# A change to a kernel

A Trainium2 kernel in raw Bass. Each change is traced through the code before it is run; then its result is given, and at the end why.

## The kernel

This version passes the check below. Parts that the changes do not touch are left out, as marked.

~~~python
import math
from contextlib import ExitStack
import concourse.bass as bass
from concourse import mybir
def audio_tower(nc, t, out):
    f32 = mybir.dt.float32
    f32r = mybir.dt.float32r
    ALU = mybir.AluOpType
    ACT = mybir.ActivationFunctionType
    AX = mybir.AxisListType.X
    B, L, D = out.shape
    CB = 4
    NCH = B // CB
    NP = NCH // 2
    CT = CB * L
    TOK = B * L
    G = L + 1
    NS = 16
    NE = 6
# ... lines 20 to 27 stand in the diff
    NPART = 11
    LG0 = 400
# ... lines 30 to 33 left out
    SCALE = float(D // HEADS) ** -0.5
# ... lines 35 to 37 left out
    names = [("tok_b", 1), ("ln_gamma", 1), ("ln_beta", 1), ("D_b", 1), ("D_scale", 1),
             ("recall_b", 1), ("ffn_gamma", 1), ("qkv_b", 3), ("A_log", NS), ("B_b", NS),
             ("C_b", NS), ("b1", 2 * NE), ("delta_b", 1), ("gate_b", 1)]
# ... lines 41 to 45 left out
    with ctx:
        def sb(name, shape, dt=f32):
            return ctx.enter_context(nc.sbuf_tensor("s_" + name, shape, dt))
        def sem(name):
            return ctx.enter_context(nc.semaphore(name))
        xfm = sb("xfm", [128, TOK])
        xnfm = sb("xnfm", [128, TOK])
        H = sb("H", [L, B, D])
        cols = sb("cols", [128, NCOL])
        rows = sb("rows", [128, 4, D])
        ident = sb("ident", [128, 128])
        wprep = sb("wprep", [128, 6, 128])
# ... lines 58 to 84 left out
        psum = ctx.enter_context(nc.psum_tensor("psum", [128, 8, 512], f32))
# ... lines 86 to 94 left out
        def take(*shape, parts=128):
            n = 1
            for s in shape:
                n *= s
            view = R[0:parts, taken[0]:taken[0] + n]
            taken[0] += n
            assert taken[0] <= R_COLS
            if len(shape) > 1:
                ax = "abcd"[:len(shape)]
                view = view.rearrange("p (" + " ".join(ax) + ") -> p " + " ".join(ax),
                                      **{x: s for x, s in zip(ax, shape)})
            return view
        def bank(b, parts=128, n=CT):
            return psum[0:parts, b, 0:n]
# ... lines 109 to 119 left out
        def wait_apart(eng, s, value):
            eng.wait_ge(s, value)
            if not isinstance(value, int):
                eng.sem_inc(apart, 1)
        class Tally:
            def __init__(self, eng, s):
                self.eng, self.sem, self.base, self.n = eng, s, 0, 0
            def add(self, ins):
                self.n += 1
                return ins.then_inc(self.sem, 1)
            def wait(self, apart=False):
                (wait_apart(self.eng, self.sem, self.base + self.n) if apart
                 else self.eng.wait_ge(self.sem, self.base + self.n))
# ... lines 133 to 139 left out
        def stage_end(eng, k):
            eng.drain().then_inc(stage_done, 1)
            eng.wait_ge(stage_done, 4 * (k - 2))
        def fm(tile, c):
            return tile[:, bass.ds(c * CT, CT)]
        def seqs(tile, c):
            return tile[:, bass.ds(c * CB, CB), :]
        def col(name, k=0):
            return cols[:, at[name] + k:at[name] + k + 1]
# ... lines 149 to 157 left out
        def norm_stats(dve, nm, step, src, u, two=False):
# ... lines 159 to 191 left out
        def norm_second(act, nm, u, c, keep=None):
# ... lines 193 to 195 left out
            for j in range(CB):
                dst = xs1[:, u, j, :]
                if keep is not None:
                    dst = keep[:, bass.ds(c * CB + j, 1), :].rearrange("p a d -> p (a d)")
# ... lines 200 to 212 left out
        def norm_copies(act, nm, u, c, banks, scale=None, bias=None, dst=xfm, hi=None):
            for w in range(nm.n):
# ... lines 215 to 220 left out
                else:
                    act.activation(fm(hi, c), bank(b), ACT.Identity, scale=scale, bias=bias)
                    ins = act.activation(fm(xnfm, c), bank(b), ACT.Identity, scale=scale, bias=bias)
# ... lines 224 to 227 left out
        y_fm = take(2, CT)
# ... lines 229 to 250 left out
        ea = take(TOK)
        ra = take(2, TOK)
# ... lines 253 to 262 stand in the diff
        part = sb("part", [128, 2, NH])
        mean = sb("mean", [128, 2])
        skip_b = sb("skip_b", [128, 1])
# ... lines 266 to 275 left out
        last_read, y_summed = sem("last_read"), sem("y_summed")
        fresh()
        Y = xnfm
        sig = take(2, CT)
        cF = take(2, CT)
        lgx = take(2, CT)
# ... lines 282 to 293 left out
        r1 = take(B, parts=L)
        r2 = take(B, parts=L)
        r3 = take(B, parts=L)
# ... lines 297 to 304 left out
        before = take(L, parts=L)
# ... lines 306 to 323 left out
        tile_e = sb("tile_e", [1, NTILE], mybir.dt.int32)
# ... lines 325 to 346 left out
        fresh()
        hid = take(2, HT, TS)
# ... lines 349 to 355 stand in the diff
        w_proj = take(D)
        sel = take(K, 2 * HEADS)
# ... lines 358 to 367 stand in the diff
        ones4 = take(D, parts=CB)
        assert d_end <= W_AT and taken[0] == W_AT + W_COLS
        fresh()
        qkv = take(2, 3, CT)
        prod = take(K, CT)
        S_fm = take(CT, parts=OH)
        P_tm = take(2, CB, OH, parts=L)
        P_hi, P_lo = (x[0:OH, 2 * CT:4 * CT].rearrange("p (u t) -> p u t", u=2) for x in (xn_hi, xn_lo))
        spread_r = xn_hi[0:OH, 4 * CT:4 * CT + K * D].rearrange("p (o d) -> p o d", o=K)
        spread_ready, P_hi_ready = sem("spread_ready"), sem("P_hi_ready")
        pv = take(2, CT)
        pv_t = take(2, CT)
        mx = take(2, CB, HEADS, parts=L)
        sm = take(2, CB, HEADS, parts=L)
# ... lines 382 to 384 left out
        qkv_mm, qkv_ready = sem("qkv_mm"), sem("qkv_ready")
        prod_r, S_mm, S_ready = sem("at_prod"), sem("S_mm"), sem("S_ready")
        ST_ready, sub_done, exp_done, P_ready = sem("ST_ready"), sem("sub_done"), sem("exp_done"), sem("P_ready")
        PT_ready, P_fm_ready = sem("PT_ready"), sem("P_fm_ready")
# ... lines 389 to 394 stand in the diff
        srep = take(CB)
        z = take(8, 16, parts=CB)
# ... lines 397 to 401 left out
        ewp = take(NE, NPART, parts=CB)
        ewr = take(NE, parts=CB)
        ewd = take(NE, CB, parts=CB)
        ew = take(NE, CB)
# ... lines 406 to 411 left out
        srep_ready, lgt_mm, rt_max, rt_exp = sem("srep_ready"), sem("lgt_mm"), sem("rt_max"), sem("rt_exp")
        wc_ready, wcT_mm, wcT_ready = sem("wc_ready"), sem("wcT_mm"), sem("wcT_ready")
# ... lines 414 to 428 stand in the diff
        @block.sync
        def _(sp):
# ... lines 431 to 442 left out
            sp.dma_start(smallw[:, 0:NE + NPART], t["smallw"]).then_inc(wload, 16)
# ... lines 444 to 460 left out
            sp.wait_ge(last_read, NH)
            for dst, name in ((token, "token"), (before, "before"), (first_n, "first_n"),
                              (rest, "rest"), (sign, "sign"), (thr, "thr"), (tile_no, "tile_no"),
                              (tile_at, "tile_at"), (tile_rest, "tile_rest")):
                sp.dma_start(dst, t[name]).then_inc(rt_const, 16)
            sp.wait_ge(skip_mm, NH)
            sp.dma_start(w2, t["w2"]).then_inc(w2_ready, 16)
# ... lines 468 to 474 stand in the diff
            x_at = [sp.alloc_register("x_at0"), sp.alloc_register("x_at1")]
# ... lines 476 to 498 left out
            for c in range(NCH):
                if c >= 2:
                    sp.wait_ge(og_ready[c % 2], 16 * (c // 2))
                sp.dma_start(seqs(OG, c), y_rows[c * CT:(c + 1) * CT].rearrange("(b l) d -> l b d", l=L))\
# ... lines 503 to 519 left out
        def _(pool):
# ... lines 521 to 591 left out
            for n in range(NTILE):
                pool.wait_ge(id_ready, 2 + n + 1)
                pool.wait_ge(ot_ready, n + 3)
                pool.indirect_dma_start(y_rows, bass.IndirectOffsetOnAxis(ap=ids[:, n:n + 1], axis=0),
# ... lines 596 to 599 left out
            def add_expert(f, e):
                if not 0 <= f < NCH:
# ... lines 602 to 611 stand in the diff
                u = 1 - c % 2
                pool.wait_ge(nE.var_ready, c + 1)
# ... lines 614 to 622 left out
            def projection_bias(c):
                pool.wait_ge(nE.xs_ready, c + 1)
                h = seqs(H, c)
                pool.tensor_tensor(h, h, rows[0:L, 2:3, :].to_broadcast([L, CB, D]), ALU.add).then_inc(bias_added, 1)
# ... lines 627 to 636 left out
                        after_second()
            step.add(pool.memset(euler, math.e))
# ... lines 639 to 645 stand in the diff
                    rstd_e(c + 1)
                add_expert(c - 2, 0)
                add_expert(c - 2, 1)
                if 1 <= c <= NCH:
                    rstd_f(c - 1)
# ... lines 651 to 656 stand in the diff
                    second_share(c - 1)
            stage_end(pool, 5)
        @block.scalar
        def _(act):
# ... lines 661 to 665 left out
            act.sem_inc(y_fm_ready, 2)
            act.sem_inc(nA.xT_free, 2)
            def load_table(func, k):
                act.activation(unused[:, k:k + 1], ident[:, 0:1], func)
            def bias_copy(c):
# ... lines 671 to 673 left out
                act.activation(y_fm[:, u], bank(u), ACT.Identity, bias=col("tok_b"), scale=1.0)\
                    .then_inc(y_fm_ready, 1)
            def embed_norm(c):
# ... lines 677 to 680 left out
                for j in range(CB):
                    ins = act.activation(yn[:, u, j, :], bank_tm(2 + u)[:, j, :], ACT.Identity,
                                         scale=rstd0[:, u, j:j + 1], bias=nmr0[:, u, j:j + 1])
                ins.then_inc(yT_free, 1)
            def softplus(c):
                d = dl[:, 1 + c * CT:1 + c * CT + CT]
# ... lines 687 to 689 left out
                act.activation(d, d, ACT.Ln, bias=1.0, scale=1.0).then_inc(delta_act, 1)
            def weights_hi(i, s):
                act.wait_ge(wBC_ready, 16 * i + 16)
                act.activation(w_hi[:, s], wBC[:, :, :, :], ACT.Copy).then_inc(w_hi_ready, 1)
# ... lines 694 to 701 left out
            act.sem_inc(nA.xs1_ready, 2)
# ... lines 703 to 723 left out
            act.sem_inc(bc_free, NH)
# ... lines 725 to 752 left out
            def silus(i, us=(0, 1), first=False):
                for u in us:
                    n = i * 2 + u
                    act.wait_ge(prod_ready, n + 1)
                    for h in range(NH):
                        wait_apart(act, bc_mm, n * 2 * NH + h + 1)
                        act.activation(group(bufB, u, h), psum[:, h * HB:(h + 1) * HB, 0:CT], ACT.Silu,
                                       bias=cols[:, bass.ds(n + at["B_b"], 1)], scale=1.0,
# ... lines 761 to 763 left out
                    for h in range(NH):
                        wait_apart(act, bc_mm, n * 2 * NH + NH + h + 1)
                        act.activation(group(bufC, u, h), psum[:, h * HB:(h + 1) * HB, 0:CT], ACT.Silu,
                                       bias=cols[:, bass.ds(n + at["C_b"], 1)], scale=1.0).then_inc(bc_free, 1)
# ... lines 768 to 791 left out
            act.sem_inc(nC.xT_free, 2)
# ... lines 793 to 802 left out
            act.sem_inc(nC.xs1_ready, 2)
# ... lines 804 to 817 left out
            act.sem_inc(hid_ready, 2)
            act.sem_inc(ot_ready, 2)
# ... lines 820 to 824 left out
            def rows_out(t, u, stored=None):
# ... lines 826 to 828 left out
                act.activation(ot[:, u], psum[:, 6 + u, 0:D], ACT.Copy).then_inc(ot_ready, 1)
# ... lines 830 to 842 left out
            act.sem_inc(nE.xT_free, 2)
            act.mul(qb, col("qkv_b"), SCALE).then_inc(qb_ready, 1)
            act.wait_ge(qb_ready, 1)
            def normed_e(c):
# ... lines 847 to 849 left out
                for j in range(CB):
                    ins = act.activation(xs[:, u, j, :], H[:, c * CB + j, :], ACT.Identity,
                                         scale=rstd[:, u, j:j + 1], bias=nmr[:, u, j:j + 1])
# ... lines 853 to 855 left out
            act.sem_inc(nF.xT_free, 2)
            act.sem_inc(f_free, 2)
            def gelus(f, lo, hi):
                if not 0 <= f < NCH:
# ... lines 860 to 872 stand in the diff
                    act.activation(qkv[:, c % 2, k], bank(b), ACT.Identity,
                                   bias=qb if k == 0 else col("qkv_b", k),
                                   scale=SCALE if k == 0 else 1.0).then_inc(qkv_ready, 1)
            def scores_out(c):
                act.wait_ge(S_mm, 4 * (c + 1))
                act.activation(S_fm, bank(3, OH), ACT.Copy).then_inc(S_ready, 1)
            def exponential(c):
# ... lines 880 to 884 left out
                load_table(ACT.Gelu, 1)
            def shares_out(c):
                act.wait_ge(PT_ready, c + 1)
                act.activation(P_hi[:, c % 2], bank(3, OH), ACT.Copy).then_inc(P_hi_ready, 1)
            for c in range(NCH + 2):
                if c < NCH:
                    qkv_out(c)
                if c == 0:
# ... lines 893 to 911 stand in the diff
            step = Tally(dve, dve_step)
            dve.wait_ge(wload, N_PREP)
            dve.wait_ge(cols_ready, 16)
            step.add(dve.tensor_tensor(w_D[:, :], wprep[:, 0, :], rows[:, 3, :], ALU.mult))
            step.add(dve.tensor_tensor(skip_b[:, 0:1], col("D_b"), col("D_scale"), ALU.mult))
# ... lines 917 to 928 left out
            def row(k):
                return rows[0:L, k:k + 1, :].to_broadcast([L, CB, D])
# ... lines 931 to 977 left out
            def memory_bias():
                dve.wait_ge(prep_mm, 2)
                step.add(dve.tensor_copy(w_mem[:, :], psum[:, 7, 0:D]))
                dve.tensor_tensor(mem_b[:, :], psum[:, 7, D:D + 1], col("recall_b"), ALU.add).then_inc(prep_read, 1)
# ... lines 982 to 1010 left out
            dve.sem_inc(th_free, 2)
            dve.sem_inc(ea_free, 1)
            dve.sem_inc(ra_free, 2)
            dve.sem_inc(prod_ready, 2)
# ... lines 1015 to 1037 left out
            def last_read_out():
# ... lines 1039 to 1041 left out
                for h in range(NH):
                    a, b = h * HB * CT, (h + 1) * HB * CT
                    dve.scalar_tensor_tensor(bufC[:, 1, a:b], bufB[:, 1, a:b], A_c[:, n:n + 1], bufC[:, 1, a:b],
                                             ALU.mult, ALU.mult).then_inc(last_read, 1)
# ... lines 1046 to 1082 left out
            dve.wait_ge(last_read, NH)
            dve.sem_inc(hm_free, 2)
            dve.sem_inc(cT_free, 2)
            dve.sem_inc(lg_free, 2)
            def memory_read(c):
# ... lines 1088 to 1094 left out
                dve.sem_inc(hm_free, 1)
                dve.tensor_tensor(cF[:, u], cF[:, u], fm(Y, c), ALU.add).then_inc(cF_ready, 1)
            def stream_sum(c):
# ... lines 1098 to 1102 left out
                dve.sem_inc(cT_free, 1)
# ... lines 1104 to 1119 left out
            def choose(i):
# ... lines 1121 to 1127 left out
                dve.sem_inc(lg_free, 2)
# ... lines 1129 to 1138 left out
            def place(i):
# ... lines 1140 to 1148 left out
                dve.tensor_copy(slot[0:L, bass.ds(i * BP, BP)], r2[:, 0:BP]).then_inc(slot_ready, 1)
# ... lines 1150 to 1154 left out
            dve.sem_inc(ones_ready, 1)
# ... lines 1156 to 1191 left out
            dve.tensor_tensor(lg, lg, by_seq(r1, B), ALU.subtract).then_inc(rt_a, 1)
# ... lines 1193 to 1199 left out
            step.add(dve.reciprocal(r4, r2))
            step.wait()
            tt(r1, r1, r4, ALU.mult)
            tt(r3, r3, r4, ALU.mult)
            tt(r3, r3, r1, ALU.add)
            step.add(dve.tensor_scalar(r3, r3, 1e-9, None, ALU.add))
            step.wait()
            step.add(dve.reciprocal(r3, r3))
            step.wait()
            tt(gate[:, :], r1, r3, ALU.mult)
            stage_end(dve, 3)
            dve.sem_inc(id_ready, 2)
            def tile_in(t, u):
# ... lines 1213 to 1215 left out
                dve.tensor_scalar(xeT[:, u], psum[:, u, 0:TS], col("ffn_gamma"), None, ALU.mult).then_inc(xeT_ready, 1)
# ... lines 1217 to 1227 left out
                step.wait()
                norm_stats(dve, nE, step, seqs(H, c), 1 - c % 2)
# ... lines 1230 to 1237 stand in the diff
            def per_head(x):
                return x.rearrange("p j (h o) -> p j h o", o=1).to_broadcast([L, CB, HEADS, K])
            def windowed(u, o, other, k, op_out):
# ... lines 1241 to 1244 left out
                for lo, at_k in ((0, o), (E1, L - K + o)):
                    yield (o3[:, :, lo:lo + E0], q3[:, :, lo:lo + E0],
                           k3[:, :, at_k:at_k + 1].to_broadcast([128, CB, E0]))
            N = slice(0, NPART)
# ... lines 1249 to 1256 left out
            def red(o, a, op):
                step.add(dve.tensor_reduce(o, a, AX, op))
# ... lines 1259 to 1262 left out
                red(s1[7], zz[7], ALU.max)
                ts(one, zz[7], s1[7], None, ALU.is_equal)
# ... lines 1265 to 1276 stand in the diff
                dve.wait_ge(fT_ready, g + 1)
                dve.wait_ge(out_done[g % 2], 16 * (g // 2 + 1))
# ... lines 1279 to 1286 left out
            def score_products(c):
                dve.wait_ge(qkv_ready, c * 3 + 2)
                q3, k3 = (qkv[:, c % 2, k].rearrange("p (j l) -> p j l", j=CB) for k in (0, 1))
                p4 = prod.rearrange("p o (j l) -> p o j l", j=CB)
                for lo, w0 in ((0, 0), (E1, L - K)):
                    dve.tensor_tensor(
                        p4[:, :, :, lo:lo + E0],
                        q3[:, :, lo:lo + E0].rearrange("p (o j) l -> p o j l", o=1).to_broadcast([D, K, CB, E0]),
                        k3[:, :, w0:w0 + K].rearrange("p j (o l) -> p o j l", l=1).to_broadcast([D, K, CB, E0]),
# ... lines 1296 to 1329 left out
            def shares_rest(c):
                dve.wait_ge(P_hi_ready, c + 1)
                dve.tensor_tensor(P_lo[:, c % 2], bank(3, OH), P_hi[:, c % 2].bitcast(f32), ALU.subtract)\
                    .then_inc(P_fm_ready, 1)
            def router_largest(f):
                dve.wait_ge(lgt_mm, f + 1)
                sums = psum[0:CB, 5, 448:448 + NPART]
# ... lines 1337 to 1339 left out
            def router_rest(f):
                step.add(dve.scalar_tensor_tensor(zz[3], zz[2], -3e38, zz[0], ALU.mult, ALU.add))
                step.wait()
                dve.tensor_reduce(s1[3], zz[3], AX, ALU.max).then_inc(rt_max, 1)
# ... lines 1344 to 1346 left out
            def router_weights(f):
# ... lines 1348 to 1353 left out
                tt(ewp, pwT, zz[5].rearrange("p (o k) -> p o k", o=1).to_broadcast([CB, NE, NPART]), ALU.mult)
# ... lines 1355 to 1358 left out
                dve.tensor_tensor(ewd, diag, ewr.rearrange("p (e o) -> p e o", o=1).to_broadcast([CB, NE, CB]),
                                  ALU.mult).then_inc(wc_ready, 1)
            def expert_weights(f):
# ... lines 1362 to 1370 stand in the diff
                dve.wait_ge(pb_mm, c * K + o + 1)
                if o >= 3:
                    dve.wait_ge(pv_add, c * (K - 1) + o - 2)
                dst_t = pv[:, c % 2] if o == 0 else pv_t[:, o % 2]
                for dst, a, b in windowed(c % 2, o, bank(6 + o % 2), 2, dst_t):
                    ins = dve.tensor_tensor(dst, a, b, ALU.mult)
                ins.then_inc(pb_free, 1)
            first_experts(0)
            for c in range(NCH + 2):
                f, att = c - 1, c < NCH
# ... lines 1381 to 1386 stand in the diff
                    first_experts(c + 1)
                if att:
                    score_products(c)
                if c == 0:
                    dve.wait_ge(v1_hi_ready, 1)
                    dve.tensor_tensor(v1_lo[:, :, :], v1, v1_hi[:, :, :].bitcast(f32), ALU.subtract).then_inc(v1_split, 1)
# ... lines 1393 to 1395 left out
                weigh_expert(f - 1, 2)
                if att:
                    scores_less_max(c)
                weigh_expert(f - 1, 3)
                if att:
                    shares(c)
                if tail:
# ... lines 1403 to 1408 stand in the diff
                    if att:
                        offset(c, o)
# ... lines 1411 to 1423 stand in the diff
                        router_weights(f)
            store_last()
            stage_end(dve, 5)
        @block.tensor
        def _(pe):
            pe.sem_inc(y_mm, 2)
            pe.sem_inc(yT_ready, 2)
            pe.sem_inc(nA.xT_ready, 4)
            pe.sem_inc(yT_free, 2)
            def embed(c, lo, hi):
# ... lines 1434 to 1439 left out
                for n in range(lo, hi):
# ... lines 1441 to 1443 left out
                    ins = pe.matmul(bank(u).rearrange("p (b l) -> p b l", b=CB), w_emb[:, j, h, :],
# ... lines 1445 to 1454 left out
            def delta(c):
                pe.wait_ge(nA.xT_free, 2 + 2 * c + 2)
                pe.wait_ge(delta_read, c + 1)
                pe.matmul(bank(6 + c % 2), wprep[:, 1, :], fm(xnfm, c), start=True, stop=True).then_inc(delta_mm, 1)
# ... lines 1459 to 1461 left out
            pe.sem_inc(delta_read, 2)
# ... lines 1463 to 1521 left out
            for h in range(NH):
                pe.wait_ge(last_read, h + 1)
# ... lines 1524 to 1526 left out
            pe.sem_inc(cT_ready, 2)
            pe.sem_inc(nC.xT_ready, 2)
            def read_memory(c):
# ... lines 1530 to 1537 left out
                pe.matmul(bank(2 + u), wprep[:, 2, :], fm(Y, c), start=True, stop=True).then_inc(hm_mm, 1)
# ... lines 1539 to 1554 left out
            pe.sem_inc(lg_mm, 2)
# ... lines 1556 to 1623 left out
            for s in (xT_mm, h_mm, o_mm):
                pe.sem_inc(s, 2)
# ... lines 1626 to 1646 left out
            def keep_busy(n):
                for _ in range(n):
                    pe.matmul(bank(2), w_proj, w_qkv.rearrange("p k d -> p (k d)")[:, 0:CT], start=True, stop=True)
# ... lines 1650 to 1653 left out
            pe.wait_ge(og_ready[0], 16)
            keep_busy(6)
# ... lines 1656 to 1688 stand in the diff
                    ins = pe.transpose(bank_tm(7)[:, j, :], facc[:, j * L:(j + 1) * L], ident[:, :])
# ... lines 1690 to 1700 stand in the diff
            def qkv_of(c):
                pe.wait_ge(nE.xT_free, c + 3)
                if c:
                    pe.wait_ge(pb_free, c * K)
                for k, b in enumerate((6, 7, 3)):
                    pe.matmul(bank(b), w_qkv[:, k, :], fm(xfm, c), start=True, stop=True).then_inc(qkv_mm, 1)
            def project(c):
                if c + 1 < NCH:
                    pe.wait_ge(qkv_ready, (c + 1) * 3 + 1)
# ... lines 1710 to 1715 left out
            def quarter(q):
                return psum[32 * q:min(32 * q + 32, OH), 3, 0:CT]
            def scores(c):
                pe.wait_ge(qkv_ready, c * 3 + 3)
                for q in range(4):
                    m = min(32, OH - 32 * q)
                    pe.matmul(quarter(q), rpb_w[:, 32 * q:32 * q + m], posc, start=True, stop=False)
                for o in range(K):
                    m = min(32, OH - 32 * (o % 4))
# ... lines 1725 to 1733 left out
            def shares_fm(c):
                pe.wait_ge(P_ready, c + 1)
                for j in range(CB):
                    ins = pe.transpose(psum[0:OH, 3, j * L:(j + 1) * L], P_tm[:, c % 2, j], ident[0:L, 0:L])
                ins.then_inc(PT_ready, 1)
            def spread_out(c, o):
# ... lines 1740 to 1745 left out
                elif o == 1:
# ... lines 1747 to 1750 left out
                pe.matmul(bank(6 + o % 2), spread_r[:, o, :], P_lo[:, c % 2], start=True, stop=False)
                pe.matmul(bank(6 + o % 2), spread_r[:, o, :], P_hi[:, c % 2], start=False, stop=True).then_inc(pb_mm, 1)
            def router_logits(f):
                pe.wait_ge(srep_ready, f + 1)
                pe.matmul(psum[0:CB, 5, 448:448 + NPART], srep, smallw[:, NE:NE + NPART], start=True, stop=True)\
# ... lines 1756 to 1760 left out
            for c in range(NCH + 2):
                f, att = c - 1, c < NCH
# ... lines 1763 to 1785 stand in the diff
                    pe.wait_ge(wF_ready, 8 * 16)
                    pe.wait_ge(v1_split, 1)
                for o in range(K):
# ... lines 1789 to 1795 stand in the diff
                        router_logits(f)
# ... lines 1797 to 1806 stand in the diff
    import numpy as np
    import concourse.bacc as bacc
    from concourse.bass_utils import run_bass_kernel_spmd
    a = {k: np.asarray(v) for k, v in inp.items()}
    B, S, C = a["x"].shape
    L = (S - 16) // 8 + 1
    G, D, CB, NS, NE, K, HEADS = L + 1, 128, 4, 16, 6, 7, 16
    f = np.float32
    def c_(x):
        return np.ascontiguousarray(x)
    t = {}
    x = a["x"][:, :G * 8].reshape(B // CB, CB, G, 512).transpose(0, 3, 1, 2)
    t["xg"] = c_(x.reshape(B // CB, 4, 128, CB * G).transpose(0, 2, 1, 3))
    w = a["L0_tok_W"].reshape(C, 2, 8, D).transpose(2, 0, 1, 3).reshape(4, 128, 2, D)
    t["w_emb"] = c_(w.transpose(1, 0, 2, 3))
    one = lambda k: a[k].reshape(D, 1)
    b1 = a["L1_ffn_b1"]
    t["cols"] = c_(np.concatenate([
        one("L0_tok_b"), one("L0_attn_ln_gamma"), one("L0_attn_ln_beta"), one("L0_attn_D_b"),
        one("L0_attn_D_scale"), one("L0_attn_recall_b"), one("L0_ffn_gamma"),
        a["L1_attn_qkv_b"].reshape(3, D).T, a["L0_attn_A_log"], a["L0_attn_B_b"].reshape(D, NS),
        a["L0_attn_C_b"].reshape(D, NS), b1[:, :2 * D].reshape(NE * 2, D).T,
        np.broadcast_to(a["L0_attn_delta_b"].reshape(1, 1), (D, 1)),
        np.broadcast_to(a["L0_attn_gate_b"].reshape(1, 1), (D, 1))], axis=1))
    t["rows"] = c_(np.broadcast_to(np.stack([a["L0_tok_gamma"], a["L0_tok_beta"], a["L1_attn_proj_b"],
                                             a["L0_attn_D_scale"]])[None], (128, 4, D)))
    t["ident"] = np.eye(128, dtype=f)
    t["w_full"] = c_(np.stack([a["L0_attn_D_W"], np.broadcast_to(a["L0_attn_delta_W"], (D, D)),
                               np.broadcast_to(a["L0_attn_gate_W"], (D, D))], axis=1))
# ... lines 1836 to 1861 left out
    t["sign"] = c_(np.broadcast_to(s.astype(f)[None], (L, NE)))
    t["thr"] = (first_n[:, None] + 128 * np.arange(NTHR)[None]).astype(f)[None]
    t["tile_no"] = np.arange(NTILE).astype(f)[None]
    t["tile_at"] = (np.where(s > 0, low, low + RX - 128)[None] - empty[:, None]
                    + 128 * s[None] * np.arange(NTILE)[:, None]).astype(f)[None]
# ... lines 1867 to 1870 left out
    bw = a["L0_attn_B_W"].reshape(D, D, NS).transpose(2, 0, 1)
    cw = a["L0_attn_C_W"].reshape(D, D, NS).transpose(2, 0, 1)
    t["wBC"] = c_(np.stack([bw, cw], axis=2).reshape(NS // 2, 2, D, 2, D).transpose(0, 2, 1, 3, 4))
    t["w1"] = c_(a["L0_ffn_w1"].transpose(1, 0, 2))
    t["w2"] = c_(a["L0_ffn_w2"].reshape(NE, 4, D, D).transpose(2, 0, 1, 3))
    t["w_qkv"] = c_(a["L1_attn_qkv_w"].reshape(3, D, D).transpose(2, 0, 1))
    t["w_proj"] = c_(a["L1_attn_proj_w"].T)
    head = np.arange(D) // (D // HEADS)
    sel = np.zeros((D, K, 2 * HEADS), f)
    spread = np.zeros((K * HEADS, K, D), f)
    rpb_w = np.zeros((K, K * HEADS), f)
    for o in range(K):
        at_o = 2 * HEADS * (o % 4) + HEADS * (o // 4)
        sel[np.arange(D), o, HEADS * (o // 4) + head] = 1
        spread[at_o + head, o, np.arange(D)] = 1
        for c in range(K):
            rpb_w[c, at_o:at_o + HEADS] = a["L1_attn_rpb"][:, c + o]
    t["sel"], t["spread"], t["rpb_w"] = sel, spread, rpb_w
    pos = np.arange(L)
# ... lines 1890 to 1899 stand in the diff
    pw = np.zeros((11, NE), f)
    for i, p in enumerate(parts):
        for j, q in enumerate(p):
            pw[i, j] = q / 6
    t["pwT"] = c_(np.broadcast_to(pw.T[None], (CB, NE, 11)))
    t["diag"] = c_(np.broadcast_to(np.eye(CB, dtype=f)[:, None, :], (CB, NE, CB)))
# ... lines 1906 to 1908 left out
    aps = {k: nc.dram_tensor("in_" + k, v.shape, f32, kind="ExternalInput").ap() for k, v in t.items()}
# ... lines 1910 to 1913 left out
~~~

## The check

Each version is built for the chip and then run in the instruction-level simulator with its race detector on. The run must end, and the outputs must be finite and agree with the reference within bounds. A version can fail by a data race, a semaphore race, a deadlock, NaN or inf, wrong values, a read of memory that it has not written, or a refusal by the build. The simulator fills memory that was never written with NaN and refuses most reads of bytes that still belong to an earlier tile.

## Change 1, to the kernel above

~~~diff
--- before.py
+++ after.py
@@ -20,8 +20,10 @@
     HID = 512
     HT = HID // D
     FF = 341
-    FT = 3
-    FR = FF - 2 * D
+    FT = 2
+    NR = -(-NE * (FF - FT * D) // D)
+    NU = NE + 1
+    NT1 = NE * FT + NR
     K = 7
     HEADS = 16
     OH = K * HEADS
@@ -253,10 +255,10 @@
         dl = take(1 + TOK)
         wBC = sb("wBC", [128, 2, 2, D])
         NPAIR = NS // 2
-        split_hi = sb("split_hi", [128, NE * FF], f32r)
-        split_lo = sb("split_lo", [128, NE * FF], f32r)
+        split_hi = sb("split_hi", [128, NT1 * D], f32r)
+        split_lo = sb("split_lo", [128, NT1 * D], f32r)
         w_hi, w_lo = (x[:, 0:8 * D].rearrange("p (s u k d) -> p s u k d", s=2, u=2, k=2) for x in (split_hi, split_lo))
-        v1_hi, v1_lo = (x[:, :].rearrange("p (e f) -> p e f", e=NE) for x in (split_hi, split_lo))
+        v1_hi, v1_lo = (x[:, :].rearrange("p (n f) -> p n f", n=NT1) for x in (split_hi, split_lo))
         xn_hi = sb("xn_hi", [128, TOK], f32r)
         xn_lo = sb("xn_lo", [128, TOK], f32r)
         w_hi_ready, w_split, x_split = sem("w_hi_ready"), sem("w_split"), sem("x_split")
@@ -349,7 +351,7 @@
         assert taken[0] <= 6 * CT
         taken[0] = R_COLS - B * D
         OG = take(B, D, parts=L)
-        W_COLS = 3 * D + D + K * 2 * HEADS + K * D + OH + CT + NE * FF + 3 * NE * D + NE + NE + NE * NPART + NE * CB + D
+        W_COLS = 3 * D + D + K * 2 * HEADS + K * D + OH + CT + 2 * NT1 * D + NR + NR * NE + NE + NE * NPART + NE * CB + D
         W_AT = R_COLS - B * D - W_COLS
         taken[0] = W_AT
         w_qkv = take(3, D)
@@ -358,10 +360,10 @@
         spread = take(K, D, parts=OH)
         rpb_w = take(OH, parts=K)
         posc = take(CT, parts=K)
-        v1 = take(NE, FF)
-        v2 = take(NE, 2, D)
-        v2b = take(NE, D, parts=FR)
-        b1b = take(NE, parts=FR)
+        v1 = take(NT1, D)
+        v2 = take(NT1, D)
+        b1r = take(NR)
+        rmask = take(NR, NE)
         b2T = take(NE)
         pwT = take(NE, NPART, parts=CB)
         diag = take(NE, CB, parts=CB)
@@ -389,6 +391,9 @@
         pb_mm, pb_free = sem("pb_mm"), sem("pb_free")
         proj_mm = sem("proj_mm")
         fh = take(3, FT, CT)
+        fr = take(NR, CT)
+        wr = take(NR, CB)
+        wrt = take(NR, CB, NE)
         facc = take(CT)
         ftmp = take(2, CT)
         fo = take(2, CB, D, parts=L)
@@ -414,15 +419,25 @@
         ew_mm, ewT_ready, bb_mm, ew_ready = sem("ew_mm"), sem("ewT_ready"), sem("bb_mm"), sem("ew_ready")
         pv_add = sem("pv_add")
         facc_add = sem("facc_add")
+        fr_weighed, fr_out = sem("fr_weighed"), sem("fr_out")
         f_mm, f_free = sem("f_mm"), sem("f_free")
         fo_mm, fo_free = sem("fo_mm"), sem("fo_free")
         fT_ready, out_ready = sem("fT_ready"), sem("out_ready")
         out_done = [sem("out_done0"), sem("out_done1")]
         FFN = ([(1, e, j) for e in (0, 1, 2) for j in range(FT)]
                + [(2, e, j) for e in (0, 1) for j in range(FT)]
-               + [(1, e, j) for e in (3, 4) for j in range(FT)] + [(2, e, j) for e in (2, 3) for j in range(FT)]
-               + [(1, 5, 0), (1, 5, 1)] + [(2, 4, j) for j in range(FT)] + [(1, 5, 2)]
-               + [(2, 5, j) for j in range(FT)])
+               + [(1, 3, 0), (1, 3, 1)] + [(1, NE, r) for r in range(NR)]
+               + [(1, 4, 0), (1, 4, 1)] + [(2, e, j) for e in (2, 3) for j in range(FT)]
+               + [(1, 5, 0), (1, 5, 1)] + [(2, e, j) for e in (4, 5) for j in range(FT)]
+               + [(2, NE, r) for r in range(NR)])
+        ORDER1 = [(e, j) for layer, e, j in FFN if layer == 1]
+        def tile_no1(f, e, j):
+            return f * NT1 + ORDER1.index((e, j))
+        def unit_out(eng, f, e):
+            if e == NE:
+                eng.wait_ge(fr_out, f + 1)
+            else:
+                eng.wait_ge(fo_free, f * NE + e + 1)
         NF = len(FFN)
         LAST = (7, 6, 5, 3)
         block = ctx.enter_context(nc.Block())
@@ -468,7 +483,7 @@
             for dst, name in ((w_qkv, "w_qkv"), (w_proj, "w_proj"), (sel, "sel"), (spread, "spread"),
                               (rpb_w, "rpb_w"), (posc, "posc")):
                 sp.dma_start(dst, t[name]).then_inc(wE_ready, 16)
-            for dst, name in ((v1, "v1"), (v2, "v2"), (v2b, "v2b"), (b1b, "b1b"), (b2T, "b2T"), (pwT, "pwT"),
+            for dst, name in ((v1, "v1"), (v2, "v2"), (b1r, "b1r"), (rmask, "rmask"), (b2T, "b2T"), (pwT, "pwT"),
                               (diag, "diag"), (ones4, "ones4")):
                 sp.dma_start(dst, t[name]).then_inc(wF_ready, 16)
             sp.wait_ge(tile_ready, 2)
@@ -602,10 +617,10 @@
                     return
                 if e == 0 and f:
                     pool.wait_ge(fT_ready, f)
-                pool.wait_ge(fo_free, f * NE + e + 3)
+                unit_out(pool, f, e)
                 if e:
-                    pool.wait_ge(facc_add, f * NE + e + 2)
-                a3, t3 = (x.rearrange("p (j l) -> p j l", j=CB) for x in (facc, ftmp[:, e % 2]))
+                    pool.wait_ge(facc_add, f * NU + e)
+                a3, t3 = (x.rearrange("p (j l) -> p j l", j=CB) for x in (facc, ftmp[:, (f * NU + e) % 2]))
                 other = bb.rearrange("p (j o) -> p j o", o=1).to_broadcast([D, CB, L]) if e == 0 else a3
                 pool.tensor_tensor(a3, t3, other, ALU.add).then_inc(facc_add, 1)
             def rstd_e(c):
@@ -639,7 +654,7 @@
             step.wait()
             rstd_e(0)
             for c in range(NCH + 2):
-                add_expert(c - 3, 5)
+                add_expert(c - 3, NE)
                 if 1 <= c <= NCH:
                     projection_bias(c - 1)
                 if c + 1 < NCH:
@@ -651,6 +666,7 @@
                 add_expert(c - 2, 2)
                 add_expert(c - 2, 3)
                 add_expert(c - 2, 4)
+                add_expert(c - 2, 5)
                 if c < NCH:
                     weighted_sum(c, lambda: second_share(c - 1) if c else None)
                 elif c == NCH:
@@ -860,13 +876,27 @@
                     return
                 for layer, e, j in FFN[lo:hi]:
                     if layer == 1:
-                        kk = D if j < 2 else FR
+                        i = tile_no1(f, e, j)
                         if j == 0:
-                            act.wait_ge(fo_mm, f * NE + e + 1)
-                        act.wait_ge(f_mm, (f * NE + e) * FT + j + 1)
-                        act.activation(fh[0:kk, e % 3, j], bank(j % 2 if e % 2 == 0 else (j + 1) % 2, kk), ACT.Gelu,
-                                       bias=col("b1", 2 * e + j) if j < 2 else b1b[:, e:e + 1], scale=1.0)\
+                            if e == NE:
+                                last_read = (f - 1) * NU + NE + 1
+                            elif e < 3:
+                                last_read = (f - 1) * NU + e + 4
+                            else:
+                                last_read = f * NU + e - 2
+                            if last_read > 0:
+                                act.wait_ge(fo_mm, last_read)
+                        act.wait_ge(f_mm, i + 1)
+                        act.activation(fr[:, j] if e == NE else fh[:, e % 3, j], bank(i % 2), ACT.Gelu,
+                                       bias=b1r[:, j:j + 1] if e == NE else col("b1", 2 * e + j), scale=1.0)\
                             .then_inc(f_free, 1)
+            def rest_out(f):
+                if not 0 <= f < NCH:
+                    return
+                g = f * NU + NE
+                act.wait_ge(fo_mm, g + 1)
+                act.wait_ge(facc_add, g - 1)
+                act.activation(ftmp[:, g % 2], bank((2, 4)[g % 2]), ACT.Copy).then_inc(fr_out, 1)
             def qkv_out(c):
                 for k, b in enumerate((6, 7, 3)):
                     act.wait_ge(qkv_mm, c * 3 + k + 1)
@@ -893,19 +923,20 @@
                     act.wait_ge(wF_ready, 8 * 16)
                     act.activation(spread_r, spread, ACT.Copy).then_inc(spread_ready, 1)
                     act.activation(v1_hi[:, :, :], v1, ACT.Copy).then_inc(v1_hi_ready, 1)
-                gelus(c - 2, 18, 21)
+                gelus(c - 2, 16, 18)
                 if c < NCH:
                     scores_out(c)
                     exponential(c)
-                gelus(c - 2, 27, 33)
+                gelus(c - 2, 22, 24)
                 if c < NCH:
                     shares_out(c)
                 if 1 <= c <= NCH:
                     norm_copies(act, nF, (c - 1) % 2, c - 1, (5, 5), dst=xnfm, hi=xn_hi)
-                gelus(c - 1, 0, 9)
+                rest_out(c - 2)
+                gelus(c - 1, 0, 12)
                 if c + 1 < NCH:
                     norm_copies(act, nE, c % 2, c + 1, (7, 7))
-                gelus(c - 1, 15, 18)
+                gelus(c - 1, 12, 16)
             stage_end(act, 5)
         @block.vector
         def _(dve):
@@ -1230,8 +1261,6 @@
             def normed_f(c):
                 dve.wait_ge(nF.rstd_ready, c + 1)
                 norm_apply(dve, nF, c % 2, c)
-            dve.sem_inc(fo_free, 2)
-            dve.sem_inc(facc_add, 2)
             for u in range(2):
                 dve.sem_inc(out_done[u], 16)
             E0, E1 = K // 2, L - K // 2
@@ -1265,12 +1294,21 @@
             def weigh_expert(f, e):
                 if not 0 <= f < NCH:
                     return
-                dve.wait_ge(facc_add, f * NE + e + 1)
-                dve.wait_ge(fo_mm, f * NE + e + 4)
+                g = f * NU + e
+                if g >= 2:
+                    dve.wait_ge(facc_add, g - 1)
+                dve.wait_ge(fo_mm, g + 1)
                 w = ew[:, e].rearrange("p (j o) -> p j o", o=1).to_broadcast([D, CB, L])
-                dve.tensor_tensor(ftmp[:, e % 2].rearrange("p (j l) -> p j l", j=CB),
-                                  bank((2, 4)[e % 2]).rearrange("p (j l) -> p j l", j=CB), w, ALU.mult)\
+                dve.tensor_tensor(ftmp[:, g % 2].rearrange("p (j l) -> p j l", j=CB),
+                                  bank((2, 4)[g % 2]).rearrange("p (j l) -> p j l", j=CB), w, ALU.mult)\
                     .then_inc(fo_free, 1)
+            def weigh_rest(f):
+                if not 0 <= f < NCH:
+                    return
+                dve.wait_ge(f_free, 2 + tile_no1(f, NE, NR - 1) + 1)
+                r3 = fr.rearrange("p r (j l) -> p (r j) l", j=CB)
+                w = wr.rearrange("p r (j o) -> p (r j) o", o=1).to_broadcast([D, NR * CB, L])
+                dve.tensor_tensor(r3, r3, w, ALU.mult).then_inc(fr_weighed, 1)
             def store_chunk(g):
                 if not 0 <= g < NCH:
                     return
@@ -1362,9 +1400,13 @@
                 dve.wait_ge(ew_mm, f + 1)
                 step.add(dve.tensor_copy(ew, psum[:, 5, 464:464 + NE * CB].rearrange("p (e b) -> p e b", e=NE)))
                 step.wait()
+                step.add(dve.tensor_tensor(
+                    wrt, rmask.rearrange("p r (o e) -> p r o e", o=1).to_broadcast([D, NR, CB, NE]),
+                    ew.rearrange("p e (o b) -> p o b e", o=1).to_broadcast([D, NR, CB, NE]), ALU.mult))
                 step.add(dve.tensor_tensor(ewb, ew, b2T.rearrange("p (e o) -> p e o", o=1).to_broadcast([D, NE, CB]),
                                            ALU.mult))
                 step.wait()
+                step.add(dve.tensor_reduce(wr, wrt, AX, ALU.add))
                 dve.tensor_reduce(bb, ewb.rearrange("p e b -> p b e"), AX, ALU.add).then_inc(ew_ready, 1)
                 dve.wait_ge(ew_ready, f + 1)
             def offset(c, o):
@@ -1381,6 +1423,8 @@
                 tail = 0 <= f < NCH
                 if 0 <= f - 1:
                     expert_weights(f - 1)
+                    if not att:
+                        weigh_rest(f - 1)
                 weigh_expert(f - 1, 0)
                 weigh_expert(f - 1, 1)
                 if c + 1 < NCH:
@@ -1403,6 +1447,9 @@
                     normed_f(f)
                 if att:
                     shares_rest(c)
+                weigh_expert(f - 1, 4)
+                if att:
+                    weigh_rest(f - 1)
                 if tail:
                     split_stream(f)
                 for o in range(K):
@@ -1411,13 +1458,12 @@
                     if o == 0:
                         if tail:
                             stream_sums(f)
-                        weigh_expert(f - 1, 4)
+                        weigh_expert(f - 1, 5)
                     if o == 1 and tail:
                         router_largest(f)
                     if o == 2 and tail:
                         router_rest(f)
                     if o == 3:
-                        weigh_expert(f - 1, 5)
                         if tail:
                             router_second(f)
                     if o == 5 and tail:
@@ -1656,33 +1702,40 @@
             pe.sem_inc(nE.xT_ready, 2)
             norm_transposes(pe, nE, 1, 0, (7, 7))
             pe.sem_inc(nF.xT_ready, 2)
-            pe.sem_inc(fo_mm, 3)
             def ffn(f, lo, hi):
                 if not 0 <= f < NCH:
                     return
                 for layer, e, j in FFN[lo:hi]:
-                    kk = D if j < 2 else FR
+                    n = FT * e + j
                     if layer == 1:
                         if (e, j) == (0, 0):
                             pe.wait_ge(xf_split, f + 1)
-                        pe.wait_ge(f_free, (f * NE + e) * FT + j + 1)
-                        o = bank(j % 2 if e % 2 == 0 else (j + 1) % 2, kk)
-                        w_hi_, w_lo_ = v1_hi[:, e, j * D:j * D + kk], v1_lo[:, e, j * D:j * D + kk]
-                        pe.matmul(o, w_hi_, fm(xn_lo, f % 2), start=True, stop=False)
-                        pe.matmul(o, w_lo_, fm(xn_hi, f % 2), start=False, stop=False)
-                        pe.matmul(o, w_hi_, fm(xn_hi, f % 2), start=False, stop=True).then_inc(f_mm, 1)
+                        i = tile_no1(f, e, j)
+                        pe.wait_ge(f_free, i + 1)
+                        o = bank(i % 2)
+                        pe.matmul(o, v1_hi[:, n], fm(xn_lo, f % 2), start=True, stop=False)
+                        pe.matmul(o, v1_lo[:, n], fm(xn_hi, f % 2), start=False, stop=False)
+                        pe.matmul(o, v1_hi[:, n], fm(xn_hi, f % 2), start=False, stop=True).then_inc(f_mm, 1)
                     else:
+                        g = f * NU + e
+                        tiles = NR if e == NE else FT
                         if j == 0:
-                            pe.wait_ge(fo_free, f * NE + e + 1)
-                            pe.wait_ge(f_free, 2 + (f * NE + e) * FT + FT)
-                        w = v2[:, e, j, :] if j < 2 else v2b[:, e, :]
-                        ins = pe.matmul(bank((2, 4)[e % 2]), w, fh[0:kk, e % 3, j], start=(j == 0), stop=(j == FT - 1))
-                        if j == FT - 1:
+                            if g >= 2:
+                                unit_out(pe, (g - 2) // NU, (g - 2) % NU)
+                            if e == NE:
+                                pe.wait_ge(fr_weighed, f + 1)
+                            else:
+                                pe.wait_ge(f_free, 2 + tile_no1(f, e, FT - 1) + 1)
+                        ins = pe.matmul(bank((2, 4)[g % 2]), v2[:, n], fr[:, j] if e == NE else fh[:, e % 3, j],
+                                        start=(j == 0), stop=(j == tiles - 1))
+                        if j == tiles - 1:
                             ins.then_inc(fo_mm, 1)
             def result_tm(g):
                 if not 0 <= g < NCH:
                     return
-                pe.wait_ge(facc_add, g * NE + NE + 2)
+                pe.wait_ge(facc_add, (g + 1) * NU)
+                if g + 3 < NCH:
+                    pe.wait_ge(qkv_ready, (g + 3) * 3 + 2)
                 if g:
                     pe.wait_ge(out_ready, g)
                 for j in range(CB):
@@ -1690,11 +1743,11 @@
                 ins.then_inc(fT_ready, 1)
             def result_last():
                 g = NCH - 1
-                pe.wait_ge(facc_add, g * NE + NE + 1)
+                pe.wait_ge(facc_add, g * NU + NE)
                 pe.wait_ge(out_ready, g)
                 for j in range(CB):
                     pe.matmul(psum[0:L, LAST[j], 0:D], facc[:, j * L:(j + 1) * L], ident[:, :], start=True, stop=False)
-                pe.wait_ge(fo_free, 2 + NCH * NE)
+                pe.wait_ge(fr_out, NCH)
                 for j in range(CB):
                     pe.matmul(psum[0:L, LAST[j], 0:D], ftmp[:, 1, j * L:(j + 1) * L], ident[:, :],
                               start=False, stop=True).then_inc(fT_ready, 1)
@@ -1763,23 +1816,23 @@
                 tail = 0 <= f < NCH
                 if att:
                     qkv_of(c)
-                ffn(f - 1, 18, 20)
+                ffn(f - 1, 16, 18)
                 if tail:
                     project(f)
-                ffn(f - 1, 20, 21)
+                ffn(f - 1, 18, 19)
                 result_tm(c - 3)
-                ffn(f - 1, 21, 22)
+                ffn(f - 1, 19, 20)
                 if att:
                     scores(c)
-                ffn(f - 1, 22, 24)
+                ffn(f - 1, 20, 22)
                 if att:
                     scores_tm(c)
                 if c < 2:
                     keep_busy(5)
-                ffn(f - 1, 24, 33)
+                ffn(f - 1, 22, 26)
                 if att:
                     shares_fm(c)
-                ffn(f - 1, 33, 35)
+                ffn(f - 1, 26, 28)
                 if tail:
                     norm_transposes(pe, nF, f % 2, f, (5, 5))
                 if c == 1:
@@ -1789,7 +1842,7 @@
                     if att:
                         spread_out(c, o)
                     if o == 0:
-                        ffn(f - 1, 35, NF)
+                        ffn(f - 1, 28, NF)
                     else:
                         ffn(f, 2 * o - 2, 2 * o)
                     if o == 1 and tail:
@@ -1797,10 +1850,10 @@
                 if c + 1 < NCH:
                     pe.wait_ge(pb_free, c * K + K - 1)
                     norm_transposes(pe, nE, c % 2, c + 1, (7, 7))
-                ffn(f, 12, 15)
+                ffn(f, 12, 14)
                 if tail:
                     router_spread(f)
-                ffn(f, 15, 18)
+                ffn(f, 14, 16)
             result_last()
             stage_end(pe, 5)
 def kernel(**inp):
@@ -1890,10 +1943,19 @@
     first = np.clip(pos - K // 2, 0, L - K) - pos + K - 1
     t["posc"] = c_(np.tile((first[None] == np.arange(K)[:, None]).astype(f), (1, CB)))
     v = a["L1_ffn_W1"]
-    t["v1"] = c_(v.transpose(1, 0, 2))
-    t["v2"] = c_(a["L1_ffn_W2"][:, :2 * D].reshape(NE, 2, D, D).transpose(2, 0, 1, 3))
-    t["v2b"] = c_(a["L1_ffn_W2"][:, 2 * D:].transpose(1, 0, 2))
-    t["b1b"] = c_(b1[:, 2 * D:].T)
+    FREST = v.shape[2] - 2 * D
+    NR = -(-NE * FREST // D)
+    lie = np.arange(NE * FREST)
+    r1, r2, rb = np.zeros((D, NR * D), f), np.zeros((NR * D, D), f), np.zeros(NR * D, f)
+    r1[:, lie] = v[:, :, 2 * D:].transpose(1, 0, 2).reshape(D, -1)
+    r2[lie] = a["L1_ffn_W2"][:, 2 * D:].reshape(-1, D)
+    rb[lie] = b1[:, 2 * D:].reshape(-1)
+    rmask = np.zeros((NR * D, NE), f)
+    rmask[lie, lie // FREST] = 1
+    t["v1"] = c_(np.concatenate([v[:, :, :2 * D].transpose(1, 0, 2).reshape(D, -1), r1], axis=1).reshape(D, -1, D))
+    t["v2"] = c_(np.concatenate([a["L1_ffn_W2"][:, :2 * D].reshape(-1, D), r2]).reshape(-1, D, D).transpose(1, 0, 2))
+    t["b1r"] = c_(rb.reshape(NR, D).T)
+    t["rmask"] = c_(rmask.reshape(NR, D, NE).transpose(1, 0, 2))
     t["b2T"] = c_(a["L1_ffn_b2"].T)
     parts = [(6,), (5, 1), (4, 2), (4, 1, 1), (3, 3), (3, 2, 1), (3, 1, 1, 1), (2, 2, 2), (2, 2, 1, 1),
              (2, 1, 1, 1, 1), (1, 1, 1, 1, 1, 1)]
~~~

### Trace

1. The hunks, in order.
   - Constants: FT 3→2, new NR, NU, NT1. `split_hi/lo` are resized.
   - W region: `W_COLS`, `v1`, `v2`, `b1r`, `rmask`. New takes `fr`, `wr`, `wrt`.
   - Semaphores `fr_weighed`, `fr_out`; new FFN order; `tile_no1`, `unit_out`.
   - Sync: weight DMA list on `wF_ready`.
   - Pool: `add_expert` counts, `ftmp` slot, one more unit.
   - ACT: `gelus`, `rest_out`, call ranges.
   - DVE: presets of `fo_free` and `facc_add` removed; `weigh_expert`, `weigh_rest`, `wrt`/`wr`; calls moved.
   - PE: preset of `fo_mm` removed; `ffn`, `result_tm`, `result_last`, ranges.
   - Host: packing of v1, v2, b1r, rmask.

2. Constants. FF−2·128 = 85, and 6·85 = 510, so NR = 4, NU = 7, NT1 = 16. FFN indices: 0-5 layer 1 of e0..2; 6-9 units 0,1; 10-11 e3; 12-15 rest tiles; 16-17 e4; 18-21 units 2,3; 22-23 e5; 24-27 units 4,5; 28-31 unit 6. NF = 32. PE's ranges are 0-12 over o=1..6, 12-14, 14-16, then 16-18, 18-19, 19-20, 20-22, 22-26, 26-28, 28-32: each index once. ACT's ranges cover 0-12, 12-16, 16-18, 22-24: every layer 1 tile, in the same order.

3. Space. v1, v2 and their biases held 2046+2304+6 = 4356 columns; now 4096+4+24 = 4124, and W_COLS sums the same terms as the takes. W_AT rises by 232. The working takes change by −3CT+4CT+16+96 = CT+112. R_COLS and L are in lines left out, so no total can be formed. The split tensors grow by 2 columns each; `w_hi` needs 1024 of 2048.

4. Host layout. v1 is [D, 12·128 | 512], so tile n = 2e+j, and n = 12+r for e=6, as `n = FT * e + j` gives. v2 uses the same row order. Lanes 510 and 511 have zero weights, zero bias and zero mask: gelu gives 0. The mask marks `lie // FREST`, the expert of each hidden row. Weighting hidden values before the second product gives the same sum as weighting afterwards, because `ew` is constant per sequence.

5. Who writes the new names? The DMA list still has 8 entries and the waits are `8 * 16`. ACT waits there before reading v1, and so before reading b1r. DVE waits `v1_hi_ready` at c=0, ordering rmask. PE waits `wF_ready` at c=1, before v2.

6. Layer 1 banks. Tile i uses bank i%2. PE waits `f_free >= i+1`; with ACT's preset of 2, that means tile i−2 was read. For f=0, i=0 and 1 pass at once, and i=2 needs 3, one gelu. The count carries across chunks: f=1 starts at 16, bank 0, needing tile 14 out. ACT waits `f_mm >= i+1`.

7. Can `fh[:, e % 3]` be overwritten early? For f=0,e=3 the wait is `fo_mm >= 1`, unit 0. For f=1,e=0 it is 0+0+4 = 4, unit 3, the slot's former reader. For fr at f=1 it is 7, unit 6. Negative values are skipped. Units finish in order 0..6, and the removed presets match the new counts. The local `last_read` only shadows the semaphore inside `gelus`, where it is not used as one.

8. Unit banks: (2,4)[g%2], g = 7f+e. PE at g=2 waits `fo_free >= 1`; at g=7 it waits for (0,5), count 6; at g=8 for (0,6), `fr_out >= 1`; the last g works alike. ACT's read of bank (2,4)[g%2] and DVE's neighbouring read are in different banks. `keep_busy` writes bank 2 only for c<2, on PE itself, before the first unit.

9. `ftmp` and `facc`. DVE writing g waits `facc_add >= g-1`, the add of g−2. ACT in `rest_out` waits the same. Pool's add of g waits for its unit and `facc_add >= g`; at e=0 it waits `fT_ready >= f`. `bb` is rewritten only after weigh 5 of the former chunk, which saw add 3. The last chunk's rest is never added by Pool; `result_last` reads `ftmp[:, 1]`. Its g = 7(NCH−1)+6 is odd when NCH is even, and NP = NCH//2 pairs the chunks; `fr_out >= NCH` covers it.

10. Is `wr` ready for `weigh_rest`? `wrt` is followed by `step.wait()`. The `wr` reduce precedes the `bb` reduce, whose increment DVE then awaits with `ew_ready`. The Trainium skill says the VectorE queue is strict FIFO, and that a semaphore wait is what makes a same-engine read-after-write safe; the wait on the later instruction covers the former. This matters at c=NCH and NCH+1, where `weigh_rest` follows at once.

11. Shapes. `wrt` is [128,4,4,6], three free dims, as in `score_products`. `p (r j) l` merges, since the r step CT equals 4·L. All these operands are in SBUF at partition 0; PSUM reads come from DVE and ACT only, and Pool touches only SBUF.

12. `fr` order: the gelu of tile 11 makes `f_free` 2+16f+12, exactly DVE's wait. DVE increments `fr_weighed`, PE waits f+1, unit 6 increments `fo_mm`, and ACT's next fr write waits for that.

13. Deadlock, iteration c with f'=c−2. PE's first new wait is unit 2 on weigh 0, at the top of DVE, fed by the previous `router_spread`. `result_tm(c-3)` needs Pool's add 6 at the top of c, fed by ACT's `rest_out` of c−1. Weigh 1 needs that same add. Unit 4 needs weigh 2, ahead of `scores_less_max`; weigh 3 needs unit 3 (index 21), ahead of `scores_tm`. Weigh 4 needs unit 4 (index 25), ahead of `shares_fm`, and add 2, which follows `rstd_f`; `normed_f` has already awaited that. Unit 6 needs weigh 4 and `fr_weighed`, both before DVE's offset loop. ACT's `rest_out` needs unit 6 at o=0; then unit 1 of the next chunk, at o=5, needs `fr_out`. No cycle appears.

14. Bank 7 in `result_tm`: at c<NCH, `qkv_ready >= 3c+2` shows the k evacuation done. At c=NCH that wait is absent; does DVE's offset read of chunk NCH−1 still run? Pool's add 6 follows `weighted_sum(NCH-1)` in program order, which consumes those offsets, and `facc_add` carries it. The interior of `weighted_sum` is left out.

15. No fault was found. The riskiest new access is the in-place `fr` product, closed by `f_free`, `fr_weighed` and `fo_mm`. What stays open is the unseen size of the working region, and left-out lines that might still use FT. The forecast is a pass.

Verdict before the run: it passes the check (chance of passing: 83 in 100).

### Result

The version passed the check.

## Why change 1 passed

A near version failed with a data race:

~~~text
PsumBankConflict: PSUM bank conflict (core 0): PE WRITE(psum) and the earlier Activation READ(psum) both use PSUM bank 7, partitions 0-31, and nothing orders them: the earlier instruction is Activation instruction #514 and engine PE is only synchronized with Activation instructions through #513.
Prior Instruction I-2179 : ACT Activation wait:S[qkv_mm]>=11 out=[dt.float32@s_R_set+1472:[[29441, 128], [1, 368]]] in=[dt.float32@psum_set+3584:[[4096, 128], [1, 368]], dt.float32@s_cols_set+8:[[72, 128], [1, 1]], 1, 0] func=ActivationFunctionType.Identity  update:S[qkv_ready]++1
[cut]
~~~

From that version to this one:

~~~diff
--- before.py
+++ after.py
@@ -1735,4 +1735,6 @@
                     return
                 pe.wait_ge(facc_add, (g + 1) * NU)
+                if g + 3 < NCH:
+                    pe.wait_ge(qkv_ready, (g + 3) * 3 + 2)
                 if g:
                     pe.wait_ge(out_ready, g)
~~~

`result_tm` is where the near version broke: PE writes bank 7 there, just after ACT has drained the k part of `qkv` from the same bank. `pe.wait_ge(qkv_ready, (g + 3) * 3 + 2)` orders them.

At c=3, g=0 and the wait is for 11. The near version lacks it. Its message names ACT's bank 7 read, waiting `qkv_mm>=11` and incrementing `qkv_ready`. PE was synchronized only through ACT #513, likely the bank 6 copy seen by `project`'s wait for 10.

The kernel before the change needed no such line. Its FFN index 20, issued before `result_tm`, waited on `f_free` for the gelu of (4,0), which ACT ran after `qkv_out(c)`. In the new order PE issues indices 16, 17 and 18 first. Tile 13, the latest layer 1 tile among them, waits only for gelus through tile 11, which ACT finishes an iteration earlier.

The deciding rule, that two engines on one PSUM bank and quadrant must be ordered, is in the message and in the Trainium skill's PSUM page, which says that the chip raises `PSUM_COLLISION` instead of stalling.

For g+3 >= NCH no `qkv_of` follows. The last bank 7 reads, DVE's, are likely ordered through Pool and `facc_add`; the interior of `weighted_sum` is not printed.

The trace in hindsight. The forecast was right. Step 14 decided it: at c<NCH `qkv_ready >= 3c+2` shows bank 7's k part evacuated, which is the pair in the near version's message. It did not see that the reordering had removed the older `f_free` protection, and step 15 named the `fr` product as the riskiest access instead.

Two false steps. Step 3 puts `L` in lines left out; `B, L, D = out.shape` is printed, and only its value is not given. Step 8: "`keep_busy` writes bank 2 only for c<2"; `keep_busy(6)` also runs ahead of the loop, on PE too, and before the first unit.

Steps 3, 14 and 15 left doubts on unprinted lines: the space total, the interior of `weighted_sum`, and leftover uses of FT. The pass settles all three for the build and the simulator.

To carry over. When a change reorders or thins the work ahead of a PSUM write, list which earlier wait on another counter incidentally ordered that bank's last reader, and check that one still does, or that a direct wait replaces it.
